# A change to a kernel

A Trainium2 kernel in raw Bass. Each change is traced through the code before it is run; then its result is given, and at the end why.

## The inputs

From the reference program:

~~~python
kernel_name = 'mk_decoder_postln_d1_seqx_r8_a140e9'
~~~

The reference program's inputs, by name, type and shape:

~~~text
x: float32 [32, 100, 128]
ctx_1024: float32 [32, 1444, 128]
L0_attn_W_r: float32 [128, 128]
L0_attn_b_r: float32 [128]
L0_attn_W_k: float32 [128, 128]
L0_attn_b_k: float32 [128]
L0_attn_W_v: float32 [128, 128]
L0_attn_b_v: float32 [128]
L0_attn_W_g: float32 [128, 128]
L0_attn_b_g: float32 [128]
L0_attn_W_o: float32 [128, 128]
L0_attn_b_o: float32 [128]
L0_attn_decay: float32 [16, 1, 1]
L0_attn_eta: float32 [16, 1, 1]
L0_attn_time_mix_r: float32 [1, 1, 128]
L0_attn_time_mix_k: float32 [1, 1, 128]
L0_attn_time_mix_v: float32 [1, 1, 128]
L0_attn_time_mix_g: float32 [1, 1, 128]
L0_attn_gn_weight: float32 [128]
L0_attn_gn_bias: float32 [128]
L0_xattn_Wq: float32 [128, 128]
L0_xattn_bq: float32 [128]
L0_xattn_Wk: float32 [128, 128]
L0_xattn_bk: float32 [128]
L0_xattn_Wv: float32 [128, 128]
L0_xattn_bv: float32 [128]
L0_xattn_Wo: float32 [128, 128]
L0_xattn_bo: float32 [128]
L0_ffn_gate_w: float32 [8, 128]
L0_ffn_gate_b: float32 [8]
L0_ffn_w1: float32 [8, 128, 128]
L0_ffn_b1: float32 [8, 128]
L0_ffn_w2: float32 [8, 128, 128]
L0_ffn_b2: float32 [8, 128]
L0_ffn_w3: float32 [8, 128, 128]
L0_ffn_b3: float32 [8, 128]
~~~

## The kernel

This version passes the check below. Parts that the changes do not touch are left out, as marked.

~~~python
from contextlib import ExitStack
import concourse.bass as bass
from concourse import mybir
F32 = mybir.dt.float32
BF16 = mybir.dt.bfloat16
I32 = mybir.dt.int32
U32 = mybir.dt.uint32
ALU = mybir.AluOpType
ACT = mybir.ActivationFunctionType
AX = mybir.AxisListType
RMAX = bass.bass_isa.ReduceOp.max
B, T, C = 32, 100, 128
H, D = 16, 8
S = 1444
E, TOPK = 8, 2
G = 4
NG = B // G
GT = G * T
Q4 = 4
NQ = H // Q4
# ... lines 21 to 26 stand in the diff
ROWS = SLOTS * 16
UNITS = 2
UC = 4 * 2 * T
KC = (482, 482, 480)
NU = KT * UNITS
SS = 3
# ... lines 33 to 39 left out
def rows_of(t):
    return LAST if t == KT - 1 else 128
def build(nc, xT, xn, ctxT, Wrkvg, brkvg, mix, WoT, vec_c, bias_t, dec_in, eta_in,
          Wq, Wk, Wv, Wxo, gate_wT, gate_b, dec_all_in, headsel_in, w1, w2, w3, b12, b3, ident_in, iota_in, out):
    with ExitStack() as ctx:
        def sb(name, shape, dt=F32):
            return ctx.enter_context(nc.sbuf_tensor(name, shape, dt))
        def sem(name):
            return ctx.enter_context(nc.semaphore(name))
        rkv_d = nc.dram_tensor("rkv_d", (B, T, 3 * C), F32).ap()
        wkv_d = nc.dram_tensor("wkv_d", (B, T, C), F32).ap()
        qparts_d = nc.dram_tensor("qparts_d", (3, C, B * T), BF16).ap()
        kparts_d = nc.dram_tensor("kparts_d", (2, 3, C, S), BF16).ap()
        ident = sb("ident", [128, 128])
# ... lines 54 to 60 left out
        wo_s = sb("wo_s", [C, C])
        vecc = sb("vecc", [C, 4])
        bias_s = sb("bias_s", [T, 4, C])
        dec = sb("dec", [128, Q4])
        root_eta = sb("root_eta", [T, 2 * H])
        wq_s = sb("wq_s", [C, C])
        wk_s = sb("wk_s", [C, C])
        wv_s = sb("wv_s", [C, C])
# ... lines 69 to 72 left out
        x1 = sb("x1", [T, B + 1, C])
        dec_all = sb("dec_all", [1, 2, H])
        clip_test = sb("clip_test", [1, 4, H])
        flags = sb("flags", [1, 4], I32)
        headsel = sb("headsel", [C, H])
        qabs = sb("qabs", [C, B + 1])
# ... lines 79 to 86 stand in the diff
            return v
        at = [0]
# ... lines 89 to 137 stand in the diff
        b3_s = view(carve(C), C, rows=E)
        x2, fin, pr, cw = ([view(carve(G * k), G * k, rows=T).rearrange("p (b n) -> p b n", b=G) for _ in range(2)]
                           for k in (C, C, E, E))
        x2T, h1, h2 = ([view(carve(GT), GT) for _ in range(2)] for _ in range(3))
# ... lines 142 to 145 left out
        ps = ctx.enter_context(nc.psum_tensor("ps", [128, 8, 512], F32))
# ... lines 147 to 152 left out
        proj_done = sem("proj_done")
        bias_done = sem("bias_done")
        sig_done = sem("sig_done")
        gated = sem("gated")
# ... lines 157 to 160 left out
        rkv_out = [sem(f"rkv_out{i}") for i in range(2)]
        rkv_in = sem("rkv_in")
        chain = sem("chain")
# ... lines 164 to 168 left out
        clip_sig = sem("clip_sig")
        clip_flag = sem("clip_flag")
        wkv_ready = sem("wkv_ready")
        wkv_out = sem("wkv_out")
# ... lines 173 to 184 stand in the diff
        kst_in = [sem(f"kst_in{i}") for i in range(2)]
        chore_posted = sem("chore_posted")
        chore_taken = sem("chore_taken")
        score1 = sem("score1")
        score1_read = sem("score1_read")
        rmax_ready = sem("rmax_ready")
        amax_ready = sem("amax_ready")
        scored = sem("scored")
# ... lines 193 to 198 stand in the diff
        flag_ready = sem("flag_ready")
        y_ready = sem("y_ready")
        x2_ready = sem("x2_ready")
        x2T_posted = sem("x2T_posted")
# ... lines 203 to 216 left out
        out_stored = [sem(f"out_stored{i}") for i in range(2)]
# ... lines 218 to 225 left out
        def passed(eng):
            eng.sem_inc(waits_passed, 1)
        def chained(eng, sm, base):
            n = [0]
            def link(ins):
                n[0] += 1
                ins.then_inc(sm, 1)
                eng.wait_ge(sm, base + n[0])
            return link, n
        N_STEP = 13
        @block.sync
# ... lines 237 to 242 stand in the diff
            load_x(0)
            load_x(1)
            for dst, src in ((b_rkvg, brkvg), (ident, ident_in), (iota, iota_in), (wo_s, WoT), (vecc, vec_c), (bias_s, bias_t), (dec, dec_in),
                             (root_eta, eta_in), (wq_s, Wq), (wk_s, Wk), (wv_s, Wv), (wxo_s, Wxo), (gw_s, gate_wT),
                             (gb_s, gate_b), (dec_all, dec_all_in), (headsel, headsel_in)):
                sp.dma_start(dst[:], src).then_inc(consts_in, 16)
            def redistribute(g):
                sp.wait_ge(rkv_out[g % 2], 16 * (g // 2) + 32)
                for q in range(NQ):
# ... lines 252 to 257 stand in the diff
                if g + 3 < NG:
                    sp.wait_ge(proj_done, g + 1 + 2)
                    load_x(g + 3)
                sp.wait_ge(rkv_ready, g + 1)
                sp.dma_start(rkv_d[g * G:(g + 1) * G].rearrange("b t n -> t b n"),
                             rkv_nat[g % 2][:, :, :]).then_inc(rkv_out[g % 2], 16)
# ... lines 264 to 297 stand in the diff
                    passed(sp)
                    sp.dma_start(kparts_d[u, :, :, o:o + w].rearrange("s c n -> c s n"), kpart[:, :, o:o + w]
                                 ).then_inc(kpart_out, 16)
                    o += w
                sp.wait_ge(kpart_out, 16 * 3 * (b + 1))
                passed(sp)
# ... lines 304 to 313 stand in the diff
                    passed(sp)
# ... lines 315 to 321 stand in the diff
            around(B - 2, 0, 0, B - 1)
            around(B - 1, 1, None, 0)
            sp.wait_ge(kst_in[0], 16 * 3 * SLOTS * (B // 2 + 1))
            sp.wait_ge(y_ready, B)
            for dst, src in zip(wexp, (w1, w2, w3)):
                sp.dma_start(dst[:, :, :], src.rearrange("e d o -> d e o")).then_inc(experts_in, 16)
            sp.dma_start(b12_s[:, :, :], b12).then_inc(experts_in, 16)
            sp.dma_start(b3_s[:, :], b3).then_inc(experts_in, 16)
            with sp.Fori(0, NG // 2) as gg:
                for u in range(2):
                    g = gg * 2 + u
                    sp.wait_ge(out_ready, g + 1)
                    passed(sp)
                    sp.dma_start(out[bass.ds(g * G, G)].rearrange("b t n -> t b n"), fin[u][:, :, :]
                                 ).then_inc(out_stored[u], 16)
            for u in range(2):
# ... lines 338 to 343 stand in the diff
                    g = gg * 2 + u
                    pe.wait_ge(xg_in[u], 16 * (gg + 1))
                    pe.wait_ge(bias_done, g + 1)
                    for b in range(G):
                        o = ps[0:T, 4 * u + b, :]
# ... lines 349 to 382 stand in the diff
                for s in range(2):
                    for e in range(2):
                        last = nc.tensor.transpose(ps[0:T, 7, s * 256 + e * 112:s * 256 + e * 112 + 128],
                                                   acc_s[:, s * 200 + e * 100:s * 200 + e * 100 + 100], ident[:])
# ... lines 387 to 428 left out
            def attention(b, u):
# ... lines 430 to 453 left out
                with pe.Else():
                    pe.sem_inc(score1, NU)
                    for n in range(NU):
                        pe.wait_ge(exp_done, NU * (b + 1) + n - SS + 1)
                        scores(u, n).then_inc(scored, 1)
                        if n < 2:
                            pv_unit(b - 1, 1 - u, NU - 2 + n)
                        else:
                            pv_unit(b, u, n - 2)
# ... lines 463 to 481 stand in the diff
            for n in (NU - 2, NU - 1):
                pv_unit(B - 1, 1, n)
            for name in ("sums", "attn", "out"):
                i = CHORE[name] - CHORE["sums"]
                if i == 0:
                    pe.wait_ge(acc_copied, B + 1)
                pe.wait_ge(chore_taken, PRO + NCH * B + i)
# ... lines 489 to 557 left out
        def _(act):
# ... lines 559 to 582 left out
            with act.Else():
                def minus_v(t, u):
                    nc.scalar.activation(prod[u][:, :, :, D], rkv[:, bass.ds(t, 1), 64:96].rearrange(
                        "p o (h d) -> p (o h) d", d=D), ACT.Copy, scale=-1.0).then_inc(act_recur, 1)
                act.wait_ge(recur, 1)
                minus_v(0, 0)
                with act.Fori(0, T // 2) as i:
                    for u in range(2):
                        t = 2 * i + u
                        act.wait_ge(recur, t * STEPS + 1)
                        for h in range(Q4):
                            last = nc.scalar.activation(decayed[:, 64 * h:64 * h + 64],
                                                        state[u][:, 64 * h:64 * h + 64], ACT.Copy,
                                                        scale=dec[:, h:h + 1])
                        last.then_inc(act_recur, 1)
                        minus_v(t + 1, 1 - u)
# ... lines 599 to 608 stand in the diff
                flag = act.value_load(flags[0:1, 1 + u:2 + u], min_val=0, max_val=1)
                with act.If(flag):
                    for n in range(NU):
                        m = rows_of(n // 2)
                        act.wait_ge(dif_ready, NU * b + n + 1)
                        act.wait_ge(pv_done, NU * b + n + 1)
                        nc.scalar.activation(pexp[n % SS][0:m, :], dif[n % 2][0:m, :], ACT.Exp,
                                             scale=float(D) ** -0.5).then_inc(exp_done, 1)
                with act.Else():
                    for n in range(NU):
                        m = rows_of(n // 2)
                        act.wait_ge(pv_done, NU * b + n + 1)
                        act.wait_ge(scored, NU * b + n + 1)
                        nc.scalar.activation(pexp[n % SS][0:m, :].rearrange("p (a n) -> p a n", a=2),
                                             ps[0:m, 2 * (n % SS):2 * (n % SS) + 2, 0:400], ACT.Exp,
                                             scale=float(D) ** -0.5).then_inc(exp_done, 1)
# ... lines 625 to 633 left out
            def relus(g, u, last):
                for e in range(E + 1):
                    if e < E:
                        act.wait_ge(h1_posted, g * E + e + 1)
                        nc.scalar.activation(h1[e % 2][:, :], ps[:, 2 + e % 2, 0:GT], ACT.Relu,
                                             bias=b12_s[:, 0, e:e + 1]).then_inc(h1_ready, 1)
                    if e >= 1:
                        act.wait_ge(h2_posted, g * E + e)
                        act.wait_ge(h3_posted, g * E + e - 2 + 2)
                        nc.scalar.activation(h2[(e - 1) % 2][:, :], ps[:, 4 + (e - 1) % 2, 0:GT], ACT.Relu,
                                             bias=b12_s[:, 1, e - 1:e]).then_inc(h2_ready, 1)
# ... lines 645 to 654 left out
            with act.Fori(0, NG // 2 - 1) as gg:
                relus(gg * 2, 0, False)
                relus(gg * 2 + 1, 1, False)
            relus(NG - 2, 0, False)
# ... lines 659 to 664 stand in the diff
                pool.sem_inc(rprod_ready, 1)
            with pool.Else():
                with pool.Fori(0, T // 2) as i:
                    for u in range(2):
                        t = 2 * i + u
                        pool.wait_ge(recur, (t + 1) * STEPS + 1)
                        nc.gpsimd.tensor_tensor(
                            rprod.rearrange("p (h i j) -> p h i j", h=4, i=D),
                            state[1 - u].rearrange("p (h i j) -> p h i j", h=4, i=D),
                            rkv[:, bass.ds(t, 1), 0:32].rearrange("p o (h d) -> p (o h) d", d=D).unsqueeze(
                                2).broadcast_to([128, 4, D, D]), ALU.mult).then_inc(rprod_ready, 1)
            def maxima(b, u):
# ... lines 677 to 679 left out
                with pool.If(flag):
                    pool.wait_ge(rmax_ready, b + 1)
                    passed(pool)
                    nc.gpsimd.partition_all_reduce(amax[:, :], rmax[:, :], 128, RMAX).then_inc(amax_ready, 1)
                with pool.Else():
                    pool.sem_inc(amax_ready, 1)
            with pool.Fori(0, B // 2) as i:
                maxima(2 * i, 0)
                maxima(2 * i + 1, 1)
# ... lines 689 to 697 stand in the diff
            dve.sem_inc(exp_done, NU)
            link, n = chained(dve, chain, 0)
            for u in range(2):
                link(V.memset(xg[u][:, :, 0:1], 0.0))
            dve.sem_inc(xg_zero, 1)
# ... lines 703 to 715 left out
            n_pre = n[0]
            n_a = 3
# ... lines 718 to 755 left out
            link(V.tensor_tensor(clip_test[:, 2, :], clip_test[:, 2, :], clip_test[:, 0, :], ALU.mult))
            link(V.tensor_tensor(clip_test[:, 1, :], clip_test[:, 1, :], he, ALU.mult))
            link(V.scalar_tensor_tensor(clip_test[:, 3, :], clip_test[:, 2, :], 28.0, clip_test[:, 1, :], ALU.mult,
# ... lines 759 to 766 stand in the diff
                return v.unsqueeze(2).broadcast_to([128, 4, D, D])
            def over_j(v):
                return v.unsqueeze(3).broadcast_to([128, 4, D, D])
# ... lines 770 to 775 left out
            dve.sem_inc(recur, 1)
# ... lines 777 to 832 left out
            last.then_inc(var_ready, 1)
            dve.wait_ge(std_ready, 1)
            link(V.reciprocal(small[:, 84:88], small[:, 80:84]))
            for h in range(4):
                w = wkv[:, 1:T + 1, 8 * h:8 * h + 8]
                last = V.tensor_scalar(w, w, small[:, 64 + 2 * h:65 + 2 * h], small[:, 84 + h:85 + h],
# ... lines 839 to 920 stand in the diff
                dve.wait_ge(chain, base + 1)
                if not isinstance(b, int):
                    dve.wait_ge(amax_ready, b)
                V.tensor_scalar(flags[0:1, 1 + u:2 + u], clip_test[0:1, 0, 0:1], SCORE_BOUND * float(D) ** 0.5,
# ... lines 925 to 941 stand in the diff
            def take_sums(posted, base):
                link, n = chained(dve, chain, base)
                dve.wait_ge(chore_posted, posted)
# ... lines 945 to 949 left out
                V.tensor_tensor(attn[:, :, :], attn[:, :, :], bias_s[:, 1, :].rearrange("p (h d) -> p h d", d=D),
                                ALU.add).then_inc(chore_taken, 1)
            def take_attn(posted):
                dve.wait_ge(chore_posted, posted)
                V.tensor_copy(attnT[:, :], ps[:, 7, 0:T]).then_inc(chore_taken, 1)
            def take_out(b, posted):
                dve.wait_ge(chore_posted, posted)
                xb = x1[:, bass.ds(b, 1), :].rearrange("p o n -> p (o n)")
                V.tensor_tensor(xb, ps[0:T, 7, 0:C], xb, ALU.add).then_inc(chore_taken, 1)
            n_b = 3 * n_k + 1 + n_bound + n_sums
            def chore(b, u, name, base):
# ... lines 961 to 966 stand in the diff
                    take_v(b + 1, 1 - u, int(name[1]), posted)
                elif name == "sums":
                    take_sums(posted, base + 3 * n_k + 1 + n_bound)
# ... lines 970 to 973 left out
            def attention(b, u, base):
# ... lines 975 to 978 left out
                with dve.If(flag):
                    for n in range(NU):
                        un, m = n % 2, rows_of(n // 2)
                        dve.wait_ge(score1, NU * b + n + 1)
                        src = ps[0:m, 2 * (n % SS):2 * (n % SS) + 2, 0:400]
                        dst = rmax[0:m, un * UC:(un + 1) * UC].rearrange("p (a n) -> p a n", a=2)
# ... lines 985 to 992 left out
                    for n in range(NU):
                        un, m = n % 2, rows_of(n // 2)
                        dve.wait_ge(scored, NU * b + n + 1)
                        dve.wait_ge(exp_done, NU * (b + 1) + n - 1)
                        V.tensor_tensor(dif[un][0:m, :].rearrange("p (a n) -> p a n", a=2),
                                        ps[0:m, 2 * (n % SS):2 * (n % SS) + 2, 0:400],
                                        amax[0:m, un * UC:(un + 1) * UC].rearrange("p (a n) -> p a n", a=2),
                                        ALU.subtract).then_inc(dif_ready, 1)
# ... lines 1001 to 1003 left out
                with dve.Else():
                    dve.sem_inc(score1_read, NU)
                    dve.sem_inc(rmax_ready, 1)
# ... lines 1007 to 1019 stand in the diff
            base2 += B * n_b
            copy_sums(B)
            take_sums(PRO + NCH * B + 1, base2)
            take_attn(PRO + NCH * B + 2)
            take_out(B, PRO + NCH * B + 3)
            dve.wait_ge(chore_taken, PRO + NCH * B + 3)
            dve.sem_inc(y_ready, B)
# ... lines 1027 to 1043 left out
            def prepare(link, g, u, part, done):
                def src(b):
# ... lines 1046 to 1126 left out
def kernel(**inputs):
# ... lines 1128 to 1131 left out
    A, X, F = "L0_attn_", "L0_xattn_", "L0_ffn_"
# ... lines 1133 to 1167 left out
~~~

## The check

Each version is built for the chip and then run in the instruction-level simulator with its race detector on. The run must end, and the outputs must be finite and agree with the reference within bounds. A version can fail by a data race, a semaphore race, a deadlock, NaN or inf, wrong values, a read of memory that it has not written, or a refusal by the build. The simulator fills memory that was never written with NaN and refuses most reads of bytes that still belong to an earlier tile.

## Change 1, to the kernel above

~~~diff
--- before.py
+++ after.py
@@ -21,6 +21,7 @@
 KT = (S + 127) // 128
 LAST = S - (KT - 1) * 128
 PAIRS = H // 2
+ARENA = 38800
 SLOTS = 6
 K_PART = (0, 0, 0, 1, 1, 2)
 Q_PART = (0, 1, 2, 0, 1, 0)
@@ -79,8 +80,8 @@
         kabs = sb("kabs", [C, 4])
         kbound = sb("kbound", [C, 1])
         gate = sb("gate", [T, B, C])
-        arena = sb("arena", [128, 39000])
-        def view(off, n, shape=None, dt=F32, rows=128, **dims):
+        arena = sb("arena", [128, ARENA])
+        def view(off, n, dt=F32, rows=128):
             v = arena[0:rows, off:off + n]
             if dt != F32:
                 v = v.bitcast(dt)
@@ -89,49 +90,61 @@
         def carve(n):
             o = at[0]
             at[0] += n
-            assert at[0] <= 39000, at[0]
+            assert at[0] <= ARENA, at[0]
             return o
-        xg = [view(carve(G * (T + 1)), G * (T + 1)).rearrange("p (b t) -> p b t", b=G) for _ in range(2)]
-        nat = [view(carve(G * 512), G * 512, rows=T).rearrange("p (b n) -> p b n", b=G) for _ in range(2)]
-        rkv_nat = [view(carve(G * 3 * C), G * 3 * C, rows=T).rearrange("p (b n) -> p b n", b=G) for _ in range(2)]
-        gsig = view(carve(G * C), G * C, rows=T).rearrange("p (b n) -> p b n", b=G)
+        def per_batch(v):
+            return v.rearrange("p (b n) -> p b n", b=G)
         rkv = view(carve((T + 1) * 96), (T + 1) * 96).rearrange("p (t n) -> p t n", n=96)
+        over_wkv = at[0]
         wkv = view(carve((T + 1) * 32), (T + 1) * 32).rearrange("p (t n) -> p t n", n=32)
-        kv_sq = view(carve(G * 2 * C), G * 2 * C, rows=T).rearrange("p (b n) -> p b n", b=G)
-        nrm = view(carve(G * 2 * H), G * 2 * H, rows=T).rearrange("p (b n) -> p b n", b=G)
         state = [view(carve(256), 256) for _ in range(2)]
         decayed = view(carve(256), 256)
         prod = [view(carve(288), 288).rearrange("p (h i j) -> p h i j", h=4, i=D) for _ in range(2)]
         upd = view(carve(256), 256)
         rprod = view(carve(256), 256)
         small = view(carve(128), 128)
-        s1_end = at[0]
-        at[0] = 0
-        natw = [view(carve(GT * 0 + G * C), G * C, rows=T).rearrange("p (b n) -> p b n", b=G) for _ in range(2)]
-        xin = [view(carve(G * C), G * C, rows=T).rearrange("p (b n) -> p b n", b=G) for _ in range(2)]
-        attT = view(carve(GT), GT)
-        osum = view(carve(G * C), G * C, rows=T).rearrange("p (b n) -> p b n", b=G)
-        x1T = view(carve(GT), GT)
-        qres = view(carve(GT), GT)
-        qpart = view(carve(3 * GT // 2), 3 * GT // 2, dt=BF16).rearrange("p (s n) -> p s n", s=3)
-        bst = view(carve(64), 64)
-        at[0] = 0
-        ctx_s = [view(carve(S), S) for _ in range(2)]
+        stage2 = at[0]
+        at[0] = over_wkv
+        xg = [per_batch(view(carve(G * (T + 1)), G * (T + 1))) for _ in range(2)]
+        gsig = per_batch(view(carve(G * C), G * C, rows=T))
+        kv_sq = per_batch(view(carve(G * 2 * C), G * 2 * C, rows=T))
+        nrm = per_batch(view(carve(G * 2 * H), G * 2 * H, rows=T))
+        assert at[0] <= over_wkv + (T + 1) * 32
+        at[0] = stage2
+        kst0 = carve(PAIRS * S // 2)
         kres = view(carve(KC[0]), KC[0])
         kpart = view(carve(3 * S // 2), 3 * S // 2, dt=BF16).rearrange("p (s n) -> p s n", s=3)
-        kst = [view(carve(PAIRS * S // 2), PAIRS * S // 2, dt=BF16, rows=ROWS).rearrange("p (h n) -> p h n", h=PAIRS)
-               for _ in range(2)]
+        over_k = at[0]
+        ctx_s = [view(carve(S), S) for _ in range(2)]
         qst = [view(carve(PAIRS * T), PAIRS * T, dt=BF16, rows=ROWS).rearrange(
             "p (h e t) -> p h e t", h=PAIRS, e=2) for _ in range(2)]
         vst = [view(carve(KT * 256), KT * 256).rearrange("p (k h n) -> p k h n", k=KT, h=PAIRS) for _ in range(2)]
         pexp = [view(carve(UC), UC) for _ in range(SS)]
-        dif = [view(carve(UC), UC) for _ in range(2)]
-        rmax = view(carve(2 * UC), 2 * UC)
-        amax = view(carve(2 * UC), 2 * UC)
         acc_s = view(carve(4 * T), 4 * T)
         rden = view(carve(H), H, rows=T)
         attn = view(carve(C), C, rows=T).rearrange("p (h d) -> p h d", h=H)
         attnT = view(carve(T), T)
+        at[0] = kst0
+        rkv_nat = [per_batch(view(carve(G * 3 * C), G * 3 * C, rows=T)) for _ in range(2)]
+        nat = [per_batch(view(carve(G * 512), G * 512, rows=T)) for _ in range(2)]
+        assert at[0] <= over_k
+        at[0] = 0
+        natw = [per_batch(view(carve(G * C), G * C, rows=T)) for _ in range(2)]
+        xin = [per_batch(view(carve(G * C), G * C, rows=T)) for _ in range(2)]
+        osum = [per_batch(view(carve(G * C), G * C, rows=T)) for _ in range(2)]
+        attT = [view(carve(GT), GT) for _ in range(2)]
+        x1T = [view(carve(GT), GT) for _ in range(2)]
+        qpart = [view(carve(3 * GT // 2), 3 * GT // 2, dt=BF16).rearrange("p (s n) -> p s n", s=3) for _ in range(2)]
+        qres = view(carve(GT), GT)
+        bst = view(carve(64), 64)
+        assert at[0] <= over_wkv
+        at[0] = 0
+        kst = [view(o, PAIRS * S // 2, dt=BF16, rows=ROWS).rearrange("p (h n) -> p h n", h=PAIRS)
+               for o in (kst0, carve(PAIRS * S // 2))]
+        dif = [view(carve(UC), UC) for _ in range(2)]
+        rmax = view(carve(2 * UC), 2 * UC)
+        amax = view(carve(2 * UC), 2 * UC)
+        assert at[0] <= stage2
         at[0] = 0
         wexp = [view(carve(E * C), E * C).rearrange("p (e n) -> p e n", e=E) for _ in range(3)]
         b12_s = view(carve(2 * E), 2 * E).rearrange("p (l e) -> p l e", l=2)
@@ -173,12 +186,17 @@
         var_ready = sem("var_ready")
         std_ready = sem("std_ready")
         natw_in = [sem(f"natw_in{i}") for i in range(2)]
-        natw_used = sem("natw_used")
-        xin_used = sem("xin_used")
-        pe_c = sem("pe_c")
-        dve_c = sem("dve_c")
+        wkvT_posted = sem("wkvT_posted")
+        attT_ready = sem("attT_ready")
+        o_posted = sem("o_posted")
+        x_added = sem("x_added")
+        x1_ready = sem("x1_ready")
+        x1T_posted = sem("x1T_posted")
+        x1T_ready = sem("x1T_ready")
+        q_posted = sem("q_posted")
+        q_high = sem("q_high")
         qpart_ready = sem("qpart_ready")
-        q_out = sem("q_out")
+        q_out = [sem(f"q_out{i}") for i in range(2)]
         ctx_in = [sem(f"ctx_in{i}") for i in range(2)]
         kpart_ready = sem("kpart_ready")
         kpart_out = sem("kpart_out")
@@ -193,6 +211,7 @@
         dif_ready = sem("dif_ready")
         exp_done = sem("exp_done")
         pv_done = sem("pv_done")
+        pool_set = sem("pool_set")
         stage2_set = sem("stage2_set")
         acc_copied = sem("acc_copied")
         kbound_ready = sem("kbound_ready")
@@ -237,6 +256,9 @@
         def _(sp):
             def load_x(g):
                 sp.dma_start(xg[g % 2][:, :, 1:T + 1], xT[:, g * G:(g + 1) * G, :]).then_inc(xg_in[g % 2], 16)
+            def load_ctx(b, u):
+                sp.dma_start(ctx_s[u][:, :], ctxT[bass.ds(b, 1)].rearrange("o c n -> (o c) n")
+                             ).then_inc(ctx_in[u], 16)
             for dst, src in ((wrkvg, Wrkvg), (mix_s, mix)):
                 sp.dma_start(dst[:], src).then_inc(wrkvg_in, 16)
             sp.wait_ge(xg_zero, 1)
@@ -252,6 +274,8 @@
                     sp.dma_start(rkv[32 * q + g * G:32 * q + g * G + G, 0:T, :].rearrange("p t (w n) -> p t w n", w=3),
                                  rkv_d[g * G:(g + 1) * G].rearrange("b t (w q n) -> q b t w n", w=3, q=NQ)[q]
                                  ).then_inc(rkv_in, 16)
+            load_ctx(0, 0)
+            load_ctx(1, 1)
             sp.wait_ge(proj_done, 1 + 1)
             load_x(2)
             for g in range(NG):
@@ -264,34 +288,7 @@
                 if g:
                     redistribute(g - 1)
             redistribute(NG - 1)
-            sp.wait_ge(wkv_ready, 1)
-            for q in range(NQ):
-                sp.dma_start(wkv_d[:, :, 32 * q:32 * q + 32], wkv[32 * q:32 * q + 32, 1:T + 1, :]).then_inc(wkv_out, 16)
-            sp.wait_ge(wkv_out, 16 * NQ)
-            with sp.Fori(0, NG // 2) as gg:
-                for u in range(2):
-                    g = gg * 2 + u
-                    sp.wait_ge(qpart_ready, g + 1)
-                    passed(sp)
-                    sp.dma_start(natw[u][:, :, :], wkv_d[bass.ds(g * G, G)].rearrange("b t n -> t b n")
-                                 ).then_inc(natw_in[u], 16)
-                    sp.dma_start(xin[u][:, :, :], xn[bass.ds(g * G, G)].rearrange("b t n -> t b n")
-                                 ).then_inc(natw_in[u], 16)
-                    sp.wait_ge(qpart_ready, g + 2)
-                    passed(sp)
-                    sp.dma_start(qparts_d[:, :, bass.ds(g * GT, GT)].rearrange("s c n -> c s n"),
-                                 qpart[:, :, :]).then_inc(q_out, 16)
-                    sp.wait_ge(q_out, 16 * (g + 1) + 16)
-                    passed(sp)
-            def load_ctx(b, u):
-                sp.dma_start(ctx_s[u][:, :], ctxT[bass.ds(b, 1)].rearrange("o c n -> (o c) n")
-                             ).then_inc(ctx_in[u], 16)
-            def move_parts(b, src, u):
-                for s in range(SLOTS):
-                    for e in range(2):
-                        sp.dma_start(qst[u][16 * s + 8 * e:16 * s + 8 * e + 8, :, e, :],
-                                     qparts_d[Q_PART[s], :, bass.ds(src * T, T)].rearrange(
-                                         "(h e p) n -> e p h n", e=2, p=8)[e]).then_inc(kst_in[u], 16)
+            def move_k(b, u):
                 o = 0
                 for i, w in enumerate(KC):
                     sp.wait_ge(kpart_ready, b * 3 + i + 1)
@@ -304,10 +301,46 @@
                 for s in range(SLOTS):
                     sp.dma_start(kst[u][16 * s:16 * s + 16, :, :],
                                  kparts_d[u, K_PART[s]].rearrange("(h p) n -> p h n", p=16)).then_inc(kst_in[u], 16)
-            sp.wait_ge(stage2_set, 1)
-            load_ctx(0, 0)
-            load_ctx(1, 1)
-            move_parts(0, 0, 0)
+            def move_q(src, u):
+                for s in range(SLOTS):
+                    for e in range(2):
+                        sp.dma_start(qst[u][16 * s + 8 * e:16 * s + 8 * e + 8, :, e, :],
+                                     qparts_d[Q_PART[s], :, bass.ds(src * T, T)].rearrange(
+                                         "(h e p) n -> e p h n", e=2, p=8)[e]).then_inc(kst_in[u], 16)
+            move_k(0, 0)
+            sp.wait_ge(wkv_ready, 1)
+            for q in range(NQ):
+                sp.dma_start(wkv_d[:, :, 32 * q:32 * q + 32], wkv[32 * q:32 * q + 32, 1:T + 1, :]).then_inc(wkv_out, 16)
+            sp.wait_ge(wkv_out, 16 * NQ)
+            def load_group(g, u):
+                sp.dma_start(natw[u][:, :, :], wkv_d[bass.ds(g * G, G)].rearrange("b t n -> t b n")
+                             ).then_inc(natw_in[u], 16)
+                sp.dma_start(xin[u][:, :, :], xn[bass.ds(g * G, G)].rearrange("b t n -> t b n")
+                             ).then_inc(natw_in[u], 16)
+            def store_q(g, u):
+                sp.wait_ge(qpart_ready, g + 1)
+                passed(sp)
+                sp.dma_start(qparts_d[:, :, bass.ds(g * GT, GT)].rearrange("s c n -> c s n"),
+                             qpart[u][:, :, :]).then_inc(q_out[u], 16)
+            load_group(0, 0)
+            load_group(1, 1)
+            sp.wait_ge(x_added, 1)
+            load_group(2, 0)
+            def q_out_x_in(g, u):
+                store_q(g, u)
+                sp.wait_ge(x_added, g + 2)
+                passed(sp)
+                load_group(g + 3, 1 - u)
+            with sp.Fori(0, NG // 2 - 2) as gg:
+                q_out_x_in(gg * 2, 0)
+                q_out_x_in(gg * 2 + 1, 1)
+            q_out_x_in(NG - 4, 0)
+            store_q(NG - 3, 1)
+            store_q(NG - 2, 0)
+            store_q(NG - 1, 1)
+            for u in range(2):
+                sp.wait_ge(q_out[u], 16 * (NG // 2 + 1))
+            move_q(0, 0)
             def around(b, u, nxt, src):
                 if nxt is not None:
                     sp.wait_ge(chore_posted, PRO + NCH * b)
@@ -315,7 +348,8 @@
                     load_ctx(nxt, u)
                 sp.wait_ge(scored, NU * b + 1)
                 passed(sp)
-                move_parts(b + 1, src, 1 - u)
+                move_q(src, 1 - u)
+                move_k(b + 1, 1 - u)
             with sp.Fori(0, B // 2 - 1) as i:
                 around(2 * i, 0, 2 * i + 2, 2 * i + 1)
                 around(2 * i + 1, 1, 2 * i + 3, 2 * i + 2)
@@ -338,6 +372,15 @@
                 sp.wait_ge(out_stored[u], 16 * (NG // 2 + 1))
         @block.tensor
         def _(pe):
+            def project_k(u, i):
+                o = sum(KC[:i])
+                return nc.tensor.matmul(ps[:, 7, 0:KC[i]], wk_s[:], ctx_s[u][:, o:o + KC[i]], start=True, stop=True)
+            def project_v(u, i):
+                for t in range(4 * i, 4 * i + 4):
+                    m = rows_of(t)
+                    last = nc.tensor.matmul(ps[0:m, 7, t % 4 * C:(t % 4 + 1) * C],
+                                            ctx_s[u][:, t * 128:t * 128 + m], wv_s[:], start=True, stop=True)
+                return last
             pe.wait_ge(mixed_w, 2)
             with pe.Fori(0, NG // 2) as gg:
                 for u in range(2):
@@ -349,34 +392,38 @@
                         nc.tensor.matmul(o, xg[u][:, b, 1:T + 1], w_now[:, :, :], start=True, stop=False)
                         last = nc.tensor.matmul(o, xg[u][:, b, 0:T], w_prev[:, :, :], start=False, stop=True)
                     last.then_inc(proj_done, 1)
-            with pe.Fori(0, NG // 2) as gg:
+            pe.wait_ge(ctx_in[0], 16)
+            for i, name in enumerate(("k0", "k1", "k2", "v0", "v1", "v2")):
+                if i:
+                    pe.wait_ge(chore_taken, i)
+                else:
+                    pe.wait_ge(bias_done, NG + 2)
+                (project_k if name[0] == "k" else project_v)(0, int(name[1])).then_inc(chore_posted, 1)
+            def output_projection(g, u):
+                pe.wait_ge(natw_in[u], 16 * (g - u) + 32)
+                for b in range(G):
+                    last = nc.tensor.transpose(ps[:, u, b * T:(b + 1) * T], natw[u][:, b, :], ident[0:T, 0:T])
+                last.then_inc(wkvT_posted, 1)
+                pe.wait_ge(attT_ready, g + 1)
+                for b in range(G):
+                    last = nc.tensor.matmul(ps[0:T, 2 + u, b * C:(b + 1) * C], attT[u][:, b * T:(b + 1) * T], wo_s[:],
+                                            start=True, stop=True)
+                last.then_inc(o_posted, 1)
+            def q_projection(g, u):
+                pe.wait_ge(x1_ready, g + 1)
+                for b in range(G):
+                    last = nc.tensor.transpose(ps[:, 4 + u, b * T:(b + 1) * T], osum[u][:, b, :], ident[0:T, 0:T])
+                last.then_inc(x1T_posted, 1)
+                pe.wait_ge(x1T_ready, g + 1)
+                nc.tensor.matmul(ps[:, 6 + u, 0:GT], wq_s[:], x1T[u][:, :], start=True, stop=True).then_inc(q_posted, 1)
+            output_projection(0, 0)
+            with pe.Fori(0, NG // 2 - 1) as gg:
                 for u in range(2):
-                    g = gg * 2 + u
-                    pe.wait_ge(natw_in[u], 32 * (gg + 1))
-                    pe.wait_ge(dve_c, g * 4 + 1)
-                    for b in range(G):
-                        last = nc.tensor.transpose(ps[:, 0, b * T:(b + 1) * T], natw[u][:, b, :], ident[0:T, 0:T])
-                    last.then_inc(pe_c, 1)
-                    pe.wait_ge(dve_c, g * 4 + 2)
-                    for b in range(G):
-                        last = nc.tensor.matmul(ps[0:T, 1, b * C:(b + 1) * C], attT[:, b * T:(b + 1) * T], wo_s[:],
-                                                start=True, stop=True)
-                    last.then_inc(pe_c, 1)
-                    pe.wait_ge(dve_c, g * 4 + 3)
-                    for b in range(G):
-                        last = nc.tensor.transpose(ps[:, 2, b * T:(b + 1) * T], osum[:, b, :], ident[0:T, 0:T])
-                    last.then_inc(pe_c, 1)
-                    pe.wait_ge(dve_c, g * 4 + 4)
-                    nc.tensor.matmul(ps[:, 3, 0:GT], wq_s[:], x1T[:, :], start=True, stop=True).then_inc(pe_c, 1)
-            def project_k(u, i):
-                o = sum(KC[:i])
-                return nc.tensor.matmul(ps[:, 7, 0:KC[i]], wk_s[:], ctx_s[u][:, o:o + KC[i]], start=True, stop=True)
-            def project_v(u, i):
-                for t in range(4 * i, 4 * i + 4):
-                    m = rows_of(t)
-                    last = nc.tensor.matmul(ps[0:m, 7, t % 4 * C:(t % 4 + 1) * C],
-                                            ctx_s[u][:, t * 128:t * 128 + m], wv_s[:], start=True, stop=True)
-                return last
+                    output_projection(gg * 2 + u + 1, 1 - u)
+                    q_projection(gg * 2 + u, u)
+            output_projection(NG - 1, 1)
+            q_projection(NG - 2, 0)
+            q_projection(NG - 1, 1)
             def bound():
                 return nc.tensor.matmul(ps[0:1, 7, 0:H], kbound[:], headsel[:], start=True, stop=True)
             def sums():
@@ -463,19 +510,11 @@
                         for at, name in CHORES:
                             if at == n:
                                 chore(b, u, name)
-            pe.wait_ge(stage2_set, 2)
+            pe.wait_ge(stage2_set, 1)
+            pe.wait_ge(kbound_ready, 1)
             for n in range(2):
                 pv(1, n, 1, 0)
-            pe.wait_ge(ctx_in[0], 16)
-            for i, name in enumerate(("k0", "k1", "k2", "v0", "bound", "v1", "v2")):
-                if i:
-                    pe.wait_ge(chore_taken, i)
-                if name == "bound":
-                    pe.wait_ge(kbound_ready, 1)
-                    last = bound()
-                else:
-                    last = (project_k if name[0] == "k" else project_v)(0, int(name[1]))
-                last.then_inc(chore_posted, 1)
+            bound().then_inc(chore_posted, 1)
             with pe.Fori(0, B // 2) as i:
                 attention(2 * i, 0)
                 attention(2 * i + 1, 1)
@@ -599,10 +638,28 @@
             act.wait_ge(var_ready, 1)
             nc.scalar.activation(small[:, 80:84], small[:, 64:72].rearrange("p (h n) -> p h n", n=2)[:, :, 1],
                                  ACT.Sqrt, bias=eps_s[:]).then_inc(std_ready, 1)
-            with act.Fori(0, NG) as g:
+            def scaled_wkv(g, u):
+                act.wait_ge(wkvT_posted, g + 1)
+                nc.scalar.activation(attT[u][:, :], ps[:, u, 0:GT], ACT.Identity, scale=vecc[:, 0:1],
+                                     bias=vecc[:, 1:2]).then_inc(attT_ready, 1)
+            def x1_and_q(g, u):
                 act.wait_ge(var_ready, g + 2)
                 nc.scalar.activation(bst[0:T, 40:44], bst[0:T, 32:40].rearrange("p (h n) -> p h n", n=2)[:, :, 1],
                                      ACT.Sqrt, bias=eps_s[0:T]).then_inc(std_ready, 1)
+                act.wait_ge(x1T_posted, g + 1)
+                nc.scalar.activation(x1T[u][:, :], ps[:, 4 + u, 0:GT], ACT.Copy).then_inc(x1T_ready, 1)
+                act.wait_ge(q_posted, g + 1)
+                act.wait_ge(q_out[u], 8 * (g - u) + 16)
+                nc.scalar.activation(qpart[u][:, 0, :], ps[:, 6 + u, 0:GT], ACT.Identity, bias=vecc[:, 2:3]
+                                     ).then_inc(q_high, 1)
+            scaled_wkv(0, 0)
+            with act.Fori(0, NG // 2 - 1) as gg:
+                for u in range(2):
+                    scaled_wkv(gg * 2 + u + 1, 1 - u)
+                    x1_and_q(gg * 2 + u, u)
+            scaled_wkv(NG - 1, 1)
+            x1_and_q(NG - 2, 0)
+            x1_and_q(NG - 1, 1)
             def exps(b, u):
                 act.wait_ge(flag_ready, b + 1)
                 passed(act)
@@ -659,6 +716,20 @@
             relus(NG - 1, 1, True)
         @block.gpsimd
         def _(pool):
+            n = 0
+            for u in range(2):
+                nc.gpsimd.memset(qst[u][:, :, :, :], 0.0).then_inc(pool_set, 1)
+                nc.gpsimd.memset(vst[u][:, :, :, :], 0.0).then_inc(pool_set, 1)
+                n += 2
+                pool.wait_ge(pool_set, n)
+                for e in range(2):
+                    nc.gpsimd.memset(vst[u][:, :, :, 16 * e + D:16 * e + D + 1], 1.0).then_inc(pool_set, 1)
+                    n += 1
+            for i in (1, 2):
+                nc.gpsimd.memset(pexp[i][:, :], 1.0).then_inc(pool_set, 1)
+                n += 1
+            pool.wait_ge(pool_set, n)
+            pool.sem_inc(stage2_set, 1)
             pool.wait_ge(clip_flag, 1)
             may_clip = pool.value_load(flags[0:1, 0:1], min_val=0, max_val=1)
             with pool.If(may_clip):
@@ -689,9 +760,9 @@
         @block.vector
         def _(dve):
             V = nc.vector
-            for freed in (proj_done, qpart_ready, bias_done, bias_done, dve_c, gated):
+            for freed in (proj_done, bias_done, bias_done, gated):
                 dve.sem_inc(freed, 1)
-            for stored in (*rkv_out, q_out, *out_stored):
+            for stored in (*rkv_out, *q_out, *out_stored):
                 dve.sem_inc(stored, 16)
             for freed in (pv_done, amax_ready, rprod_ready):
                 dve.sem_inc(freed, 1)
@@ -759,8 +830,44 @@
                                         ALU.subtract))
             link(V.tensor_reduce(clip_test[:, 0, 0:1], clip_test[:, 3, :], AX.X, ALU.min))
             V.tensor_scalar(flags[0:1, 0:1], clip_test[:, 0, 0:1], 0.0, None, ALU.is_lt).then_inc(clip_flag, 1)
+            n_pre += NG * n_a + n[0]
+            n_k, n_bound, n_sums = 3, 1, 2
+            def take_k(b, i, posted, base):
+                link, n = chained(dve, chain, base)
+                o, w = sum(KC[:i]), KC[i]
+                p = ps[:, 7, 0:w]
+                hi, mid, lo = (kpart[:, j, o:o + w] for j in range(3))
+                if not isinstance(b, int):
+                    dve.wait_ge(kpart_out, 16 * (3 * b + i - 2))
+                dve.wait_ge(chore_posted, posted)
+                link(V.tensor_scalar(hi, p, vecc[:, 3:4], None, ALU.add))
+                V.scalar_tensor_tensor(kres[:, 0:w], p, vecc[:, 3:4], hi, ALU.add, ALU.subtract
+                                       ).then_inc(chore_taken, 1)
+                dve.wait_ge(chore_taken, posted)
+                link(V.tensor_copy(mid, kres[:, 0:w]))
+                V.tensor_tensor(lo, kres[:, 0:w], mid, ALU.subtract).then_inc(kpart_ready, 1)
+                link(V.tensor_reduce(kabs[:, i:i + 1], hi, AX.X, ALU.max, apply_absolute_value=True))
+                assert n[0] == n_k
+                if i == 2:
+                    V.tensor_reduce(kabs[:, 3:4], kabs[:, 0:3], AX.X, ALU.max).then_inc(chain, 1)
+                    dve.wait_ge(chain, base + n_k + 1)
+            def bound_scores(b):
+                V.tensor_tensor(kbound[:], kabs[:, 3:4], qabs[:, bass.ds(b, 1)], ALU.mult).then_inc(kbound_ready, 1)
+            def take_v(b, u, i, posted):
+                dve.wait_ge(chore_posted, posted)
+                if not isinstance(b, int):
+                    dve.wait_ge(pv_done, NU * (b - 1) + 4)
+                dst = vst[u].rearrange("p k h (e n) -> p (k h e) n", e=2)
+                src = ps[:, 7, :].rearrange("p (k n) -> p k n", n=D)
+                if i < 2:
+                    V.tensor_copy(dst[:, 64 * i:64 * i + 64, 0:D], src).then_inc(chore_taken, 1)
+                else:
+                    V.tensor_copy(dst[:, 128:176, 0:D], src[:, 0:48, :])
+                    V.tensor_copy(dst[0:LAST, 176:192, 0:D], src[0:LAST, 48:64, :]).then_inc(chore_taken, 1)
+            for i in range(3):
+                take_k(0, i, i + 1, n_pre + n_k * i)
+            n_pre += 3 * n_k + 1
             dve.wait_ge(rkv_in, 16 * NQ * NG)
-            n_pre += NG * n_a + n[0]
             def vec_of(tile, t, o):
                 return tile[:, bass.ds(t, 1), o:o + 32].rearrange("p o (h d) -> p (o h) d", d=D)
             def over_i(v):
@@ -839,82 +946,64 @@
                                        ALU.subtract, ALU.mult)
             last.then_inc(wkv_ready, 1)
             n_norm = n[0]
-            n_c = 11
-            with dve.Fori(0, NG // 2) as gg:
-                for u in range(2):
-                    g = gg * 2 + u
-                    link, n = chained(dve, chain, g * n_c + n_pre + n_norm)
-                    dve.wait_ge(pe_c, g * 4 + 1)
-                    V.tensor_scalar(attT[:, :], ps[:, 0, 0:GT], vecc[:, 0:1], vecc[:, 1:2], ALU.mult,
-                                    ALU.add).then_inc(dve_c, 1)
-                    dve.wait_ge(pe_c, g * 4 + 2)
-                    link(V.tensor_tensor(osum[:, :, :], ps[0:T, 1, :].rearrange("p (b n) -> p b n", b=G),
-                                         bias_s[:, 0, :].unsqueeze(1).broadcast_to([T, G, C]), ALU.add))
-                    link(V.tensor_tensor(osum[:, :, :], osum[:, :, :], gate[:, bass.ds(g * G, G), :], ALU.mult))
-                    link(V.tensor_tensor(osum[:, :, :], osum[:, :, :], xin[u][:, :, :], ALU.add))
-                    for b in range(G):
-                        last = V.bn_stats(bst[0:T, 6 * b:6 * b + 6], osum[:, b, :])
-                    link(last)
-                    passed(dve)
-                    for b in range(G):
-                        last = V.bn_aggr(bst[0:T, 32 + 2 * b:34 + 2 * b], bst[0:T, 6 * b:6 * b + 6])
-                    last.then_inc(var_ready, 1)
-                    dve.wait_ge(std_ready, g + 2)
-                    link(V.reciprocal(bst[0:T, 44:48], bst[0:T, 40:44]))
-                    for b in range(G):
-                        last = V.tensor_scalar(osum[:, b, :], osum[:, b, :], bst[0:T, 32 + 2 * b:33 + 2 * b],
-                                               bst[0:T, 44 + b:45 + b], ALU.subtract, ALU.mult)
-                    last.then_inc(dve_c, 1)
-                    dve.wait_ge(dve_c, g * 4 + 3)
-                    link(V.tensor_tensor(x1[:, bass.ds(g * G + 1, G), :], osum[:, :, :],
-                                         bias_s[:, 2, :].unsqueeze(1).broadcast_to([T, G, C]), ALU.add))
-                    dve.wait_ge(pe_c, g * 4 + 3)
-                    V.tensor_copy(x1T[:, :], ps[:, 2, 0:GT]).then_inc(dve_c, 1)
-                    dve.wait_ge(pe_c, g * 4 + 4)
-                    dve.wait_ge(q_out, 16 * g + 16)
-                    link(V.tensor_scalar(qpart[:, 0, :], ps[:, 3, 0:GT], vecc[:, 2:3], None, ALU.add))
-                    link(V.scalar_tensor_tensor(qres[:, :], ps[:, 3, 0:GT], vecc[:, 2:3], qpart[:, 0, :], ALU.add,
-                                                ALU.subtract))
-                    link(V.tensor_copy(qpart[:, 1, :], qres[:, :]))
-                    link(V.tensor_tensor(qpart[:, 2, :], qres[:, :], qpart[:, 1, :], ALU.subtract))
-                    link(V.tensor_reduce(qabs[:, bass.ds(g * G, G)], qpart[:, 0, :].rearrange(
-                        "p (b t) -> p b t", b=G), AX.X, ALU.max, apply_absolute_value=True))
-                    dve.sem_inc(qpart_ready, 1)
-                    dve.sem_inc(dve_c, 1)
-                    assert n[0] == n_c, n
-            base2 = n_pre + n_norm + NG * n_c
+            dve.wait_ge(stage2_set, 1)
+            for i in range(3):
+                take_v(0, 0, i, 4 + i)
+            n_mix, n_split = 4, 3
+            def mix_in(link, g, u):
+                dve.wait_ge(o_posted, g + 1)
+                link(V.tensor_tensor(osum[u][:, :, :], per_batch(ps[0:T, 2 + u, :]),
+                                     bias_s[:, 0, :].unsqueeze(1).broadcast_to([T, G, C]), ALU.add))
+                link(V.tensor_tensor(osum[u][:, :, :], osum[u][:, :, :], gate[:, bass.ds(g * G, G), :], ALU.mult))
+                V.tensor_tensor(osum[u][:, :, :], osum[u][:, :, :], xin[u][:, :, :], ALU.add).then_inc(x_added, 1)
+                dve.wait_ge(x_added, g + 1)
+                for b in range(G):
+                    last = V.bn_stats(bst[0:T, 6 * b:6 * b + 6], osum[u][:, b, :])
+                link(last)
+                passed(dve)
+                for b in range(G):
+                    last = V.bn_aggr(bst[0:T, 32 + 2 * b:34 + 2 * b], bst[0:T, 6 * b:6 * b + 6])
+                last.then_inc(var_ready, 1)
+            def split_q(link, g, u):
+                dve.wait_ge(q_high, g + 1)
+                link(V.scalar_tensor_tensor(qres[:, :], ps[:, 6 + u, 0:GT], vecc[:, 2:3], qpart[u][:, 0, :], ALU.add,
+                                            ALU.subtract))
+                link(V.tensor_copy(qpart[u][:, 1, :], qres[:, :]))
+                V.tensor_tensor(qpart[u][:, 2, :], qres[:, :], qpart[u][:, 1, :], ALU.subtract
+                                ).then_inc(qpart_ready, 1)
+                dve.wait_ge(qpart_ready, g + 1)
+                link(V.tensor_reduce(qabs[:, bass.ds(g * G, G)], qpart[u][:, 0, :].rearrange("p (b t) -> p b t", b=G),
+                                     AX.X, ALU.max, apply_absolute_value=True))
+            def normalise_x1(link, g, u):
+                dve.wait_ge(std_ready, g + 2)
+                link(V.reciprocal(bst[0:T, 44:48], bst[0:T, 40:44]))
+                for b in range(G):
+                    last = V.tensor_scalar(osum[u][:, b, :], osum[u][:, b, :], bst[0:T, 32 + 2 * b:33 + 2 * b],
+                                           bst[0:T, 44 + b:45 + b], ALU.subtract, ALU.mult)
+                last.then_inc(x1_ready, 1)
+                dve.wait_ge(x1_ready, g + 1)
+                V.tensor_tensor(x1[:, bass.ds(g * G + 1, G), :], osum[u][:, :, :],
+                                bias_s[:, 2, :].unsqueeze(1).broadcast_to([T, G, C]), ALU.add)
+            def x1_group(g, u, base, split):
+                link, n = chained(dve, chain, base)
+                mix_in(link, g, u)
+                if split:
+                    split_q(link, g - 1, 1 - u)
+                normalise_x1(link, g, u)
+                assert n[0] == n_mix + split * n_split, n
+            base_c = n_pre + n_norm
+            x1_group(0, 0, base_c, False)
+            base_c += n_mix
+            n_c = n_mix + n_split
+            with dve.Fori(0, NG // 2 - 1) as gg:
+                x1_group(gg * 2 + 1, 1, gg * (2 * n_c) + base_c, True)
+                x1_group(gg * 2 + 2, 0, gg * (2 * n_c) + base_c + n_c, True)
+            x1_group(NG - 1, 1, base_c + (NG - 2) * n_c, True)
+            base2 = base_c + (NG - 1) * n_c
             link, n = chained(dve, chain, base2)
-            for u in range(2):
-                link(V.memset(qst[u][:, :, :, :], 0.0))
-                link(V.memset(vst[u][:, :, :, :], 0.0))
-                for e in range(2):
-                    link(V.memset(vst[u][:, :, :, 16 * e + D:16 * e + D + 1], 1.0))
-            link(V.memset(pexp[1][:, :], 1.0))
-            link(V.memset(pexp[2][:, :], 1.0))
+            split_q(link, NG - 1, 1)
             base2 += n[0]
-            dve.sem_inc(stage2_set, 2)
-            n_k, n_bound, n_sums = 3, 1, 2
-            def take_k(b, i, posted, base):
-                link, n = chained(dve, chain, base)
-                o, w = sum(KC[:i]), KC[i]
-                p = ps[:, 7, 0:w]
-                hi, mid, lo = (kpart[:, j, o:o + w] for j in range(3))
-                if not isinstance(b, int):
-                    dve.wait_ge(kpart_out, 16 * (3 * b + i - 2))
-                dve.wait_ge(chore_posted, posted)
-                link(V.tensor_scalar(hi, p, vecc[:, 3:4], None, ALU.add))
-                V.scalar_tensor_tensor(kres[:, 0:w], p, vecc[:, 3:4], hi, ALU.add, ALU.subtract
-                                       ).then_inc(chore_taken, 1)
-                dve.wait_ge(chore_taken, posted)
-                link(V.tensor_copy(mid, kres[:, 0:w]))
-                V.tensor_tensor(lo, kres[:, 0:w], mid, ALU.subtract).then_inc(kpart_ready, 1)
-                link(V.tensor_reduce(kabs[:, i:i + 1], hi, AX.X, ALU.max, apply_absolute_value=True))
-                assert n[0] == n_k
-                if i == 2:
-                    V.tensor_reduce(kabs[:, 3:4], kabs[:, 0:3], AX.X, ALU.max).then_inc(chain, 1)
-                    dve.wait_ge(chain, base + n_k + 1)
-                    V.tensor_tensor(kbound[:], kabs[:, 3:4], qabs[:, bass.ds(b, 1)], ALU.mult
-                                    ).then_inc(kbound_ready, 1)
+            bound_scores(0)
             def take_bound(b, u, posted, base):
                 dve.wait_ge(chore_posted, posted)
                 V.tensor_reduce(clip_test[0:1, 0, 0:1], ps[0:1, 7, 0:H], AX.X, ALU.max).then_inc(chain, 1)
@@ -925,17 +1014,6 @@
                                 None, ALU.is_gt).then_inc(flag_ready, 1)
                 dve.wait_ge(flag_ready, b + 1)
                 dve.sem_inc(chore_taken, 1)
-            def take_v(b, u, i, posted):
-                dve.wait_ge(chore_posted, posted)
-                if not isinstance(b, int):
-                    dve.wait_ge(pv_done, NU * (b - 1) + 4)
-                dst = vst[u].rearrange("p k h (e n) -> p (k h e) n", e=2)
-                src = ps[:, 7, :].rearrange("p (k n) -> p k n", n=D)
-                if i < 2:
-                    V.tensor_copy(dst[:, 64 * i:64 * i + 64, 0:D], src).then_inc(chore_taken, 1)
-                else:
-                    V.tensor_copy(dst[:, 128:176, 0:D], src[:, 0:48, :])
-                    V.tensor_copy(dst[0:LAST, 176:192, 0:D], src[0:LAST, 48:64, :]).then_inc(chore_taken, 1)
             def copy_sums(b):
                 dve.wait_ge(pv_done, NU * b + 3)
                 V.tensor_copy(acc_s[:, :], ps[:, 6, 0:4 * T]).then_inc(acc_copied, 1)
@@ -961,6 +1039,8 @@
                 posted = PRO + NCH * b + CHORE[name] + 1
                 if name[0] == "k":
                     take_k(b + 1, int(name[1]), posted, base + n_k * int(name[1]))
+                    if name == "k2":
+                        bound_scores(b + 1)
                 elif name == "bound":
                     take_bound(b + 1, 1 - u, posted, base + 3 * n_k + 1)
                 elif name[0] == "v":
@@ -1007,13 +1087,8 @@
                     dve.sem_inc(dif_ready, NU)
                     for _, name in CHORES:
                         chore(b, u, name, base)
-            for i in range(3):
-                take_k(0, i, i + 1, base2 + n_k * i)
-            take_v(0, 0, 0, 4)
-            take_bound(0, 0, 5, base2 + 3 * n_k + 1)
-            take_v(0, 0, 1, 6)
-            take_v(0, 0, 2, 7)
-            base2 += 3 * n_k + 1 + n_bound
+            take_bound(0, 0, 7, base2)
+            base2 += n_bound
             with dve.Fori(0, B // 2) as i:
                 attention(2 * i, 0, i * (2 * n_b) + base2)
                 attention(2 * i + 1, 1, i * (2 * n_b) + base2 + n_b)
~~~

### Trace

1. The hunks, in order.
- Constants: `ARENA = 38800` replaces 39000, and `view` loses its shape arguments.
- Carving: all stage buffers are overlaid anew.
- Semaphores: `pe_c`, `dve_c`, `natw_used` and `xin_used` go. Nine per-step semaphores, `q_out[2]` and `pool_set` come.
- SP: early `load_ctx`, `move_k` split from `move_q`, and a pipelined `load_group`/`store_q`.
- PE: k and v chores move before the output projection, which is pipelined over banks 0 to 7. `bound` moves last.
- ACT: takes the `attT`, `x1T` and `qpart` high writes.
- Pool: takes the memsets of `qst`, `vst`, `pexp`.
- DVE: `take_k` before the recurrence, `take_v` after it, then `x1_group`; `bound_scores` is split out and chain bases are recomputed.

2. Layout in words, with C=128, GT=400, S=1444.
- `rkv` 0..9696; `wkv` ..12928; `state` to `small` end at 14912 = `stage2`.
- Over `wkv`: 808+512+1024+128=2472, at most 3232.
- `kst[0]` 14912..20688, `kres` ..21170, `kpart` ..23336, `ctx_s` ..26224, `qst` ..27824, `vst` ..33968, `pexp` ..36368, `acc_s` to `attnT` ..37012, under 38800.
- `rkv_nat` and `nat`: 14912+3072+4096=22080, at most 23336.
- Stage C from 0: 1024+1024+1024+800+800+1200+400+64=6336, at most 9696.
- `kst[1]` 0..5776, `dif` ..7376, `rmax` ..8976, `amax` ..10576, at most 14912.

All asserts hold, and the arena shrinks.

3. Does any early write hit live stage-1 data? Pool memsets touch 26224..36368 only, and `load_ctx` writes 23336..26224; the printed stage-1 views end at 22080. `take_k` writes `kres`/`kpart` over the tail of `nat[1]`, on DVE after the group loop. The other readers of `nat` stand in left-out lines, where `sig_done` and `gated` tie ACT to DVE. `move_k(0, 0)` writes `kst[0]` over `rkv_nat`. `redistribute(7)` waits `rkv_out[1]` at 16*3+32=80 = 16+4*16, and `redistribute(6)` waits the same on `rkv_out[0]`, so both stores have landed.

4. Does the recurrence overwrite `xg`, `gsig`, `kv_sq` or `nrm` while in use? `dve.wait_ge(rkv_in, 16 * NQ * NG)` follows every projection and store. The prelude memsets at 703 to 715 are not printed. Row T of `rkv` (9600..9696), `state`, `prod` and `rprod` share nothing with stage A, so only a prelude write to `wkv` could hurt; none is visible.

5. Early chores. PE waits `ctx_in[0]` 16 and `bias_done` NG+2=10, which is two seeds plus eight groups, so bank 7 is free. It posts k0,k1,k2,v0,v1,v2 as 1..6, with `chore_taken` i between them. DVE takes 1..3 before `rkv_in`. SP reaches `move_k` only after the redistributions, and DVE does not wait on `kpart_out` for integer b=0, so no cycle. v0 sits in bank 7 through the recurrence; v1 waits `chore_taken` 4. DVE takes 4..6 after `stage2_set` 1. `bound` posts 7, and the old prologue also had seven chores, so `PRO` fits.

6. Chain counts. `take_k` links three times, and i=2 adds one: 3*3+1=10, added to `n_pre` before the recurrence lines. `mix_in` has 3 links and `normalise_x1` 1, so `n_mix`=4; `split_q` has 3. Group 0 takes base_c. Groups 1 and 2 take base_c+4 and +11; gg=2 covers groups 5 and 6; group 7 takes base_c+4+6*7; `base2` is base_c+4+7*7. The last `split_q` adds 3 and `take_bound` 1. The counts close.

7. Pool memsets. `pool_set` waits are 2, then 6 (two more memsets per u before the ones, which add two), and finally 10. The zero fill of `vst` is waited for before the ones column. The Trainium skill's "GPSIMD Engine Reference" warns that consecutive Pool instructions are no barrier between cores; here waits separate the overlapping writes. The final wait precedes `pool.sem_inc(stage2_set, 1)`. No operand is PSUM. `pexp[1]` and `pexp[2]` are the slots of units 22 and 23.

8. SP group loads. Groups 0 and 1 go first, then group 2 after `x_added` 1. `q_out_x_in(g)` waits `x_added` g+2 and loads g+3 into the buffer of g+1. Trips g=0..3 load 3..6, and g=4 loads 7. PE waits `natw_in[u]` at 16*(g-u)+32: 32 for g=0,1; 64 for g=2,3; 128 for g=6,7. Each is the full sum of both DMAs, and the next pair starts only after `x_added`, which follows PE's wait. The skill's warning on two in-flight DMAs sharing a semaphore is met, since only the full total is waited on. `store_q(g)` needs group g+1, already loaded.

9. Do PE, ACT and DVE deadlock? PE: op0, op1, q0, op2, q1. ACT: scaled0, scaled1, x1q0, scaled2, x1q1. DVE: mix0, norm0, mix1, split0, norm1. norm0 needs `std_ready` 2, from x1q0 after scaled1, which needs only op1's transposes. split0 needs q0, which needs `x1_ready` 1 from norm0. norm1 needs x1q1, after scaled2, which needs op2 and group 2. A middle trip repeats this; the tail is op7,q6,q7 against scaled7,x1q6,x1q7. No cycle.

10. Bank reuse after two groups. Bank u: PE waited `attT_ready` g+1. Bank 2+u: op(g+2) follows q(g), which waited `x1_ready` g+1, after mix(g). Bank 4+u: `x1T_ready` g+1 was waited. Bank 6+u: q(g+2) waits `x1_ready` g+3, which DVE raises after split(g). Does DVE collide with ACT in bank 6+u? `dve.wait_ge(q_high, g + 1)` puts DVE's read after ACT's. Bank 7 in q(1) comes after `take_v(0,0,2)`, since `x1_ready` 2 is later on DVE's strict FIFO queue.

11. SBUF reuse.
- `osum[u]`: mix(g+2) follows split(g), whose `q_high` implies PE's transposes ended.
- `attT[u]`: ACT waits `wkvT_posted` g+3, behind matmul g; matmuls complete in program order per the skill's TensorE page.
- `x1T[u]`: `q_posted` g+1 was waited.
- `qpart[u]`: could ACT overwrite the high part while DVE's `qabs` reduce, issued after `qpart_ready`, still reads it? ACT needs `q_posted` g+3, which needs `x1_ready` g+3, raised after that linked reduce. `q_out[u]` at 8*(g-u)+16 gives 16,32,48,64, where 16 is the seed and each of the others includes the store of g-2; the final 80 is 16+4*16.
- `bst` 40:44: reciprocal(g) is linked before `var_ready` of g+1.

12. Same-engine reads on DVE. The third `osum` add is waited through `x_added`, normalised `osum` through `x1_ready`, `qpart[1]` by `link`. The `x1` add has no increment. Its printed readers come much later, after waited DVE work. That closes too.

13. Entry to attention. PE waits `kbound_ready` 1, after split(7) and hence after every use of banks 0 to 7, then runs `pv` in bank 6 and `bound` in bank 7. `kst[1]`, over stage C buffers, is first written in `around(0,...)` after `scored` 1. `move_q(0, 0)` follows both `q_out` totals, and `qpart_ready` places it after the pool memsets. `kst_in[0]` gets 6+12 DMAs per round, over 17 rounds, matching `16 * 3 * SLOTS * 17`.

14. Stage 3 from 0 now covers `kst[1]` and `dif`, finished before the `chore_taken` and `y_ready` waits. The last extra `kst[0]`, `qst[0]` and `kpart` traffic lies above 14912, clear of it.

15. No fault stands in the printed lines. The riskiest new access is ACT's overwrite of `qpart[u]`, closed by the `q_posted`/`x1_ready` path and the `q_out[u]` wait. What remains is the unprinted prelude and stage A readers under the new `wkv` and `nat` overlays. The forecast is a pass.

Verdict before the run: it passes the check (chance of passing: 82 in 100).

### Result

The version passed the check.

## Why change 1 passed

A near version failed with a semaphore race:

~~~text
SemaphoreRace: The program ends on core 0 but no engine of the core is ordered after these semaphore increments. Wait for each on core 0 before the program ends (a plain Pool drain also waits for Pool's own DMAs):
  semaphore $130 natw_in0: SP (I-222) (incremented it to 144), SP (I-223) (incremented it to 160)
~~~

From that version to this one:

~~~diff
--- before.py
+++ after.py
@@ -327,11 +327,14 @@
             sp.wait_ge(x_added, 1)
             load_group(2, 0)
-            with sp.Fori(0, NG // 2 - 1) as gg:
-                for u in range(2):
-                    g = gg * 2 + u
-                    store_q(g, u)
-                    sp.wait_ge(x_added, g + 2)
-                    passed(sp)
-                    load_group((g + 3) % NG, 1 - u)
+            def q_out_x_in(g, u):
+                store_q(g, u)
+                sp.wait_ge(x_added, g + 2)
+                passed(sp)
+                load_group(g + 3, 1 - u)
+            with sp.Fori(0, NG // 2 - 2) as gg:
+                q_out_x_in(gg * 2, 0)
+                q_out_x_in(gg * 2 + 1, 1)
+            q_out_x_in(NG - 4, 0)
+            store_q(NG - 3, 1)
             store_q(NG - 2, 0)
             store_q(NG - 1, 1)
~~~

The easiest place to break is the tail of the SP load pipeline. `load_group(g + 3, 1 - u)` runs three groups ahead, so it must stop at g=4, which loads group 7.

The near version ran `sp.Fori(0, NG // 2 - 1)`, g=0..5, with `(g + 3) % NG`. At g=5 that reloads group 0 into buffer 0. `natw_in0` had reached 128 from groups 0, 2, 4 and 6, and the two surplus DMAs take it to 144 and 160, the values in the message. PE's last wait on it is 16*(6-0)+32 = 128, so nothing is ordered after them. The rule, from the message, is that some engine must be ordered after every DMA's increment before the program ends.

This version loops over g=0..3 and then calls `q_out_x_in(NG - 4, 0)`. The bare `store_q(NG - 3, 1)` replaces the sixth trip. Both `natw_in` semaphores end at 128, and PE waits for 128 on each, at g=6 and g=7.

Buffer reuse holds through `x_added`, `x1_ready`, `q_high` and `q_out[u]`, and the chain bases recount correctly.

On a chip. No chip run of this version is shown, and a pass in the simulator leaves that open.

The trace in hindsight. The forecast was right. Step 8 decided it: it counted loads 3..6, then 7, and PE's wait of 128 for g=6,7, though it did not state the end-of-program rule.

Two steps are narrow. Step 3 names `rkv_nat` under `kst[0]`; 14912..20688 also covers `nat[0]` (17984..20032) and 656 columns of `nat[1]`. Step 14 names `kst[1]` and `dif`; the printed stage 3 carves sum to 7792, so at least 416 columns of `rmax` are covered too.

Steps 3 and 4 rested on left-out prelude and stage A lines; the pass settles those doubts for the simulator only.

To carry over. When a prefetch loop in raw Bass is pipelined several groups ahead, count the last trips: some engine must be ordered after the increment of each load issued, for example by a wait that reaches the semaphore's final total, and an index wrapped by a modulo can hide a surplus load.
